# A change to a kernel

A Trainium2 kernel in raw Bass. Each change is traced through the code before it is run; then its result is given, and at the end why.

## The inputs

From the reference program:

~~~python
kernel_name = 'mk_adaln_d4_jaxref_r8_15a42c'
~~~

The reference program's inputs, by name, type and shape:

~~~text
L0_attn_x: float32 [16, 256, 256]
L0_attn_log_decay: float32 [16]
L0_attn_Wq: float32 [256, 256]
L0_attn_Wk: float32 [256, 256]
L0_attn_Wv: float32 [256, 256]
L0_attn_Wo: float32 [256, 256]
L0_attn_Wg1: float32 [256, 16]
L0_attn_Wg2: float32 [16, 256]
L0_attn_norm_w: float32 [256]
L0_ffn_lut: float32 [16]
L0_ffn_gate_idx: int32 [688, 256]
L0_ffn_up_idx: int32 [688, 256]
L0_ffn_down_idx: int32 [256, 688]
L0_c: float32 [16, 256]
L0_wmod: float32 [256, 1536]
L1_attn_Wq: float32 [256, 256]
L1_attn_Wk: float32 [256, 256]
L1_attn_Wv: float32 [256, 256]
L1_attn_Wo: float32 [256, 256]
L1_attn_lq1: float32 [8]
L1_attn_lk1: float32 [8]
L1_attn_lq2: float32 [8]
L1_attn_lk2: float32 [8]
L1_ffn_gate_w: float32 [8, 256]
L1_ffn_expert_w: float32 [8, 256, 256]
L1_ffn_expert_b: float32 [8, 256]
L1_c: float32 [16, 256]
L1_wmod: float32 [256, 1536]
L2_attn_B: float32 [128, 256]
L2_attn_C: float32 [256, 128]
L2_attn_D: float32 [256]
L2_ffn_weight: float32 [256, 256]
L2_ffn_lora_A: float32 [8, 16, 256]
L2_ffn_lora_B: float32 [8, 256, 16]
L2_ffn_router_w: float32 [8, 256]
L2_c: float32 [16, 256]
L2_wmod: float32 [256, 1536]
L3_attn_w_qkv: float32 [256, 768]
L3_attn_w_out: float32 [256, 256]
L3_attn_decay_param: float32 [16]
L3_ffn_select_weight: float32 [8, 256, 8]
L3_ffn_select_mean_diff: float32 [8, 256]
L3_ffn_imp_center: float32 [8]
L3_ffn_imp_slope: float32 [8]
L3_ffn_lora_update: float32 [8, 256, 8]
L3_ffn_lora_degen: float32 [8, 256, 8]
L3_ffn_bias_w: float32 [8, 256]
L3_ffn_debias_w: float32 [8, 256]
L3_c: float32 [16, 256]
L3_wmod: float32 [256, 1536]
~~~

## The kernel

This version passes the check below. Parts that the changes do not touch are left out, as marked.

~~~python
import math
from contextlib import ExitStack
import numpy as np
import concourse.bass as bass
from concourse import mybir
F32 = mybir.dt.float32
F32R = mybir.dt.float32r
BF16 = mybir.dt.bfloat16
I32 = mybir.dt.int32
ALU = mybir.AluOpType
ACT = mybir.ActivationFunctionType
AX = mybir.AxisListType
P = 128
B = 16
T = 256
TT = T // P
D = 256
KH = D // P
LAYERS = 4
SECTIONS = 6
LN_EPS = 1e-5
HEADS = 16
# ... lines 23 to 28 stand in the diff
QK_SCALE = (HD // 2) ** -0.5
LOW = -1e30
E = 8
NS = 64
LORA_SCALE = 2.0
PHASES = ["L0_attn", "L0_ffn", "L1_attn", "L1_ffn", "L2_attn", "L2_ffn", "L3_attn", "L3_ffn"]
class Idx:
    def __init__(self, reg, off):
        self.reg, self.off = reg, off
    def __add__(self, k):
        return Idx(self.reg, self.off + k)
    def __sub__(self, k):
        return Idx(self.reg, self.off - k)
    @property
    def n(self):
        return self.off if self.reg is None else self.reg + self.off
    @property
    def par(self):
        return self.off % 2
    @property
    def ok(self):
        return self.reg is not None or 0 <= self.off < B
class Sig:
    def __init__(self, sem, base, per):
        self.sem, self.base, self.per = sem, base, per
    def __call__(self, b, k=None):
        k = self.per if k is None else k
        if b.reg is None:
            v = self.base + self.per * b.off + k
            assert v > 0
            return self.sem, v
        return self.sem, b.reg * self.per + (self.base + self.per * b.off + k)
class Signals:
    def __init__(self, sig):
        self.stat_raw, self.stat, self.rstd_raw, self.rstd, self.xn = \
            sig("stat_raw"), sig("stat"), sig("rstd_raw"), sig("rstd"), sig("xn")
        self.xT, self.h, self.hfree, self.y, self.x = \
            sig("xT"), sig("h"), sig("hfree"), sig("y"), sig("x")
        self.acc, self.acc0, self.att, self.ax = \
            sig("acc"), sig("acc0"), sig("att"), sig("ax")
        self.bias_ps, self.clip, self.den_ps, self.e, self.ed = \
            sig("bias_ps"), sig("clip"), sig("den_ps"), sig("e"), sig("ed")
        self.ek, self.eq, self.g, self.gT, self.gT_ps = \
            sig("ek"), sig("eq"), sig("g"), sig("gT"), sig("gT_ps")
        self.gate, self.gate_ps, self.hid, self.hsq, self.ht = \
            sig("gate"), sig("gate_ps"), sig("hid"), sig("hsq"), sig("ht")
        self.htok_ps, self.k, self.k_ps, self.kg = sig("htok_ps"), sig("k"), sig("k_ps"), sig("kg")
        self.lcopy, self.logit_ps, self.mT, self.mT_ps, self.max = \
            sig("lcopy"), sig("logit_ps"), sig("mT"), sig("mT_ps"), sig("max")
        self.max_ps, self.mparts, self.ms, self.msplit, self.mx = \
            sig("max_ps"), sig("mparts"), sig("ms"), sig("msplit"), sig("mx")
        self.n_ps, self.num, self.o, self.oT, self.og = \
            sig("n_ps"), sig("num"), sig("o"), sig("oT"), sig("og")
        self.ogT, self.ogT_ps, self.oms, self.otok_ps, self.p_ps = \
            sig("ogT"), sig("ogT_ps"), sig("oms"), sig("otok_ps"), sig("p_ps")
        self.bits, self.leaf, self.tree = sig("bits"), sig("leaf"), sig("tree")
        self.parts, self.pick, self.picked, self.prob, self.pv = \
            sig("parts"), sig("pick"), sig("picked"), sig("prob"), sig("pv")
        self.q, self.q_ps, self.qs, self.rden = sig("q"), sig("q_ps"), sig("qs"), sig("rden")
        self.rl, self.rn, self.rn_raw, self.rt, self.scan = \
            sig("rl"), sig("rn"), sig("rn_raw"), sig("rt"), sig("scan")
        self.score, self.se_ps, self.split, self.sq, self.state = \
            sig("score"), sig("se_ps"), sig("split"), sig("sq"), sig("state")
        self.state_ps, self.sumk, self.tk, self.u, self.unit_ps = \
            sig("state_ps"), sig("sumk"), sig("tk"), sig("u"), sig("unit_ps")
        self.v, self.v_ps, self.wx, self.wx_ps, self.y1 = \
            sig("v"), sig("v_ps"), sig("wx"), sig("wx_ps"), sig("y1")
        self.kv = sig("kv")
        self.wide, self.wide_ps = sig("wide"), sig("wide_ps")
        self.h_hi, self.h_lo, self.hid_hi, self.hid_lo = sig("h_hi"), sig("h_lo"), sig("hid_hi"), sig("hid_lo")
        self.y_ps, self.z, self.zT_ps, self.zr, self.zz = \
            sig("y_ps"), sig("z"), sig("zT_ps"), sig("zr"), sig("zz")
def slots(eng, slot, first, steady, last):
    lo, hi = steady
    assert lo % 2 == 0 and hi % 2 == 0 and hi > lo
    for i in range(first, lo):
        slot(Idx(None, i))
    with eng.Fori(lo // 2, hi // 2) as r:
        slot(Idx(r * 2, 0))
        slot(Idx(r * 2, 1))
    for i in range(hi, last + 1):
        slot(Idx(None, i))
def layout(**inputs):
    a = {k: np.asarray(v) for k, v in inputs.items()}
    f = np.float32
    k = np.arange(P)
    two = lambda w: np.ascontiguousarray(w.reshape(KH, P, -1).transpose(1, 0, 2))
    out = {"x": a["L0_attn_x"].reshape(B, TT, P, D)}
    out["c"] = np.ascontiguousarray(np.stack([two(a[f"L{i}_c"].T) for i in range(LAYERS)], 1))
    out["wmod"] = np.stack([a[f"L{i}_wmod"] for i in range(LAYERS)])
    ident = np.eye(P, dtype=f)
    out["ident"] = ident
    for n in "qkvo":
        out[f"l0_w{n}"] = two(a[f"L0_attn_W{n}"])
    out["l0_wg1"], out["l0_wg2"] = two(a["L0_attn_Wg1"]), a["L0_attn_Wg2"]
    ld = a["L0_attn_log_decay"]
    out["l0_ld"] = ld
    out["l0_nw"] = np.ascontiguousarray(a["L0_attn_norm_w"].reshape(KH, P).T)
    age = np.arange(T)[None, :] - k[:, None]
    out["l0_age"] = np.maximum(age, 0).astype(f)
# ... lines 129 to 138 stand in the diff
    out["l2_d"] = np.ascontiguousarray(a["L2_attn_D"].reshape(KH, P).T)
    out["l3_wqkv"], out["l3_wo"] = two(a["L3_attn_w_qkv"]), two(a["L3_attn_w_out"])
    out["l3_dec"] = np.ascontiguousarray(np.repeat(a["L3_attn_decay_param"], HD).reshape(KH, P).T)
    out["l3_head"] = (k[:, None] // HD == np.arange(P // HD)[None, :]).astype(f)
    for n in "qkvo":
        w = a[f"L1_attn_W{n}"]
        if n in "qk":
            w = w.reshape(D, 8, KH, 2, 8).transpose(0, 2, 3, 4, 1).reshape(D, D)
        out[f"l1_w{n}"] = two(w)
    out["lam_v"] = np.stack([np.stack([a[f"L1_attn_lq{i}"], a[f"L1_attn_lk{i}"]]) for i in (1, 2)])
    bf = mybir.dt.np(BF16)
    low = np.where(age < 0, np.float32(LOW), np.float32(0))
    out["ident_b"] = ident.astype(bf)
    out["later4"] = np.ascontiguousarray(np.broadcast_to(low.T[:, None], (P, 4, P))).astype(bf)
    out["earlier4"] = np.ascontiguousarray(np.broadcast_to(low[:, None], (P, 4, P))).astype(bf)
    out["l1_we"] = np.ascontiguousarray(a["L1_ffn_expert_w"].reshape(E, KH, P, D).transpose(2, 1, 0, 3))
    out["l1_gw"], out["l1_eb"] = two(a["L1_ffn_gate_w"].T), a["L1_ffn_expert_b"]
    out["l2_la"], out["l2_w"] = two(a["L2_ffn_lora_A"].reshape(P, D).T), two(a["L2_ffn_weight"].T)
    out["l2_rw"] = two(a["L2_ffn_router_w"].T)
    out["l2_lb"] = np.ascontiguousarray(a["L2_ffn_lora_B"].transpose(0, 2, 1)).reshape(P, D)
    out["l2_sel"] = (np.arange(E)[:, None] == k[None, :] // (P // E)).astype(f)
    rows = lambda w: w.transpose(1, 0, 2).reshape(D, NS)
    out["l3_sw"] = two(rows(a["L3_ffn_select_weight"]))
    out["l3_up"] = two(np.concatenate([rows(a["L3_ffn_lora_update"]), np.zeros((D, E), f)], 1))
    out["l3_md"], out["l3_db"], out["l3_mdr"] = two(a["L3_ffn_select_mean_diff"].T), two(a["L3_ffn_debias_w"].T), a["L3_ffn_select_mean_diff"]
    out["l3_cs"] = np.stack([a["L3_ffn_imp_center"], a["L3_ffn_imp_slope"]], 1)
    out["l3_dg"] = np.concatenate([a["L3_ffn_lora_degen"].transpose(0, 2, 1).reshape(NS, D), a["L3_ffn_bias_w"]])
    blk = (np.arange(NS)[:, None] // (NS // E) == np.arange(E)[None, :]).astype(f)
    out["l3_blk"] = np.concatenate([blk, np.zeros((P - NS, E), f)])
    out["l3_own"] = np.concatenate([blk, np.zeros((E, E), f)])
    out["l3_e72"] = np.ascontiguousarray(np.concatenate([blk, np.eye(E, dtype=f)]).T)
    out["l3_tail"] = (np.arange(NS + E) >= NS).astype(f)[:, None]
    out["l3_one"] = np.ones((P, E), f)
    out["rank"] = np.broadcast_to(np.arange(E, 0, -1).astype(f), (P, TT, E)).copy()
    return {"in_" + k: v for k, v in out.items()}
def build(nc, ins, y_out, first=0, last=8):
    ctx = ExitStack()
    with ctx:
        def sem(name):
            return ctx.enter_context(nc.semaphore(name))
        taken = {}
        def sb(name, shape, dt=F32, stack=ctx):
            taken[stack] = taken.get(stack, 0) + math.prod(shape[1:]) * (2 if dt == BF16 else 4)
            return stack.enter_context(nc.sbuf_tensor(name, shape, dt))
        common = ["stat_raw", "stat", "rstd_raw", "rstd", "xn", "xT", "h", "hfree", "y", "x"]
        per_phase = {
            "L0_attn": {"q_ps": 1, "k_ps": 1, "v_ps": 1, "q": 1, "k": 1, "v": 1, "kg": 1,
                        "gate_ps": 1, "gate": 1, "score": 16, "prob": 16, "pv": 2, "oT": 1,
                        "otok_ps": 1, "u": 1, "sq": 1, "ms": 1, "rn_raw": 1, "rn": 1, "og": 1, "ogT_ps": 1, "ogT": 1,
                        "y_ps": 1, "bits": 1, "leaf": 1, "tree": 3, "pick": 1, "picked": 1},
            "L0_ffn": {"gate_ps": FT - 1, "gate": FT, "hid": FT, "hid_hi": FT, "hid_lo": FT, "h_hi": 1, "h_lo": 1, "y_ps": 1},
            "L1_ffn": {"logit_ps": 1, "lcopy": 1, "rt": 16, "ed": 1, "e": 1, "g": 1, "gT_ps": 1, "gT": 1,
                       "bias_ps": 1, "acc0": 1, "unit_ps": 7, "acc": 16, "h_hi": 1, "h_lo": 1},
            "L2_ffn": {"logit_ps": 1, "lcopy": 1, "rt": 16, "ed": 1, "e": 1, "g": 1, "gT_ps": 1, "gT": 1,
                       "wx_ps": 1, "wx": 1, "ax": 1, "y_ps": 1},
            "L1_attn": {"q_ps": 1, "k_ps": 1, "q": 1, "k": 1, "v": 1, "split": 4, "parts": 2, "max_ps": 24, "max": 24,
                        "msplit": 6, "mparts": 2, "mT_ps": 2, "mT": 2, "score": 24, "prob": 24, "pv": 4, "oT": 4,
                        "otok_ps": 4, "rl": 4, "u": 4, "att": 1, "sq": 1, "ms": 1, "rn_raw": 1, "rn": 1, "og": 1,
                        "ogT_ps": 1, "ogT": 1, "y_ps": 1},
            "L3_attn": {"q_ps": 1, "k_ps": 1, "q": 1, "k": 1, "eq": 1, "ek": 1, "v": 1, "kv": 1, "scan": 1, "sumk": 1,
                        "num": 1, "qs": 1, "den_ps": 1, "clip": 1, "rden": 1, "wide": 1, "wide_ps": 1, "o": 1,
                        "y_ps": 1},
            "L3_ffn": {"p_ps": 1, "htok_ps": 1, "hsq": 1, "sq": 1, "mx": 1, "ht": 1, "n_ps": 1, "zr": 3, "z": 1, "zT_ps": 1,
                       "tk": 7, "ed": 1, "e": 1, "g": 1, "oms": 1, "gT_ps": 1, "gT": 1, "se_ps": 1, "zz": 1, "y_ps": 1, "y1": 2},
            "L2_attn": {"state_ps": 1, "state": 1},
        }
        names = common + sorted({n for d in per_phase.values() for n in d})
        sems = {n: sem(n) for n in names}
        ga_in = [sem("ga_in0"), sem("ga_in1")]
        base = {n: 0 for n in names}
        sigs = []
        for p in range(first, last):
            per = {n: 1 for n in common} | per_phase.get(PHASES[p], {})
            sigs.append(Signals(lambda n: Sig(sems[n], base[n], per.get(n, 0))))
            for n, k in per.items():
                base[n] += B * k
        def ga_loaded(pl, b):
# ... lines 216 to 225 left out
        mod_sems = {n: sem("mod_" + n) for n in ("silu", "rows_ps", "col_ps", "col", "sign", "clip", "both", "ga")}
# ... lines 227 to 252 left out
        PS = ctx.enter_context(nc.psum_tensor("PS", [P, 8, 512], F32))
# ... lines 254 to 290 left out
        lut_lo = sb("lut_lo", [P, 2 * KH * INTER + FT * D])
        l2_dd_set = sem("l2_dd_set")
        ffn_size = max(taken[w] for w in taken if w is not ctx)
        beyond = ffn_size - 4 * (2 * KH * INTER + FT * D)
# ... lines 295 to 307 left out
        SLICE = (2 * KH * INTER + FT * D) // B
        l0_idx = sb("l0_idx", [P, B, SLICE], I32, work)
# ... lines 310 to 330 left out
        gate = wbuf("l0_gate", [P, TT, D])
# ... lines 332 to 357 left out
        before = l0a_size + 512 - 4 * (6 * T + 4 * FT * T + 4 * KH * T)
        work = ExitStack()
        sb("before", [P, before // 4], F32, work)
        act_sb, hid = wbuf("l0f_act", [P, T], 3), wbuf("l0f_hid", [P, T], 3)
        hid_parts = wbuf("l0f_hid_parts", [P, 2, FT, T])
        l0_h_parts = wbuf("l0_h_parts", [P, 2, KH, T])
        lut_hi = sb("lut_hi", [P, 2 * KH * INTER + FT * D], F32, work)
# ... lines 365 to 417 left out
        def ln_apply(dve, pl, s, b):
# ... lines 419 to 421 left out
            for t in range(TT):
                last_ = dve.tensor_scalar(xn[b.par][:, t, :], xb(b)[:, t, :], mv[b.par][:, t, 0:1],
                                          rs[b.par][:, t:t + 1], ALU.subtract, ALU.mult)
            last_.then_inc(s.xn.sem, 1)
        def ln_transpose(pe, pl, s, b):
# ... lines 427 to 429 left out
            for kh in range(KH):
                for t in range(TT):
                    last_ = pe.transpose(PS[:, 0, kh * T + t * P:kh * T + (t + 1) * P],
                                         xn[b.par][:, t, kh * P:(kh + 1) * P], ident[:, :])
            last_.then_inc(s.xT.sem, 1)
        def modulate(act, pl, s, b):
# ... lines 436 to 439 left out
            for kh in range(KH):
                last_ = act.activation(hT[b.par][:, kh, :], PS[:, 0, kh * T:(kh + 1) * T], ACT.Identity,
# ... lines 442 to 491 left out
        def mod_tensor(pe):
            pe.wait_ge(const_in, 16 * n_const)
            pe.wait_ge(M["silu"], 1)
            for i in range(LAYERS):
                w = wmod[i][:, :, :].rearrange("p k (s d) -> p k s d", s=SECTIONS)
                pe.wait_ge(wmod_in[i], 16)
                for kh in range(KH):
                    last_ = pe.matmul(PS[0:B, 1 + i, :], scT[:, i, kh, :], w[:, kh, 2:SECTIONS:3, :],
# ... lines 500 to 503 left out
                for sub in range(2):
                    for c in range(2):
                        for m in range(KH):
                            at = ((sub * 2 + c) * KH + m) * B
                            for kh in range(KH):
                                last_ = pe.matmul(PS[:, 5 + i % 3, at:at + B], w[:, kh, 3 * sub + c, m * P:(m + 1) * P], scT[:, i, kh, :],
# ... lines 510 to 513 left out
        def mod_scalar(act):
            act.wait_ge(const_in, 16 * n_const)
            act.activation(scT[:, :, :, :], cT[:, :, :, :], ACT.Silu).then_inc(M["silu"], 1)
# ... lines 517 to 520 left out
        def mod_vector(dve):
            for i in range(LAYERS):
                dve.wait_ge(M["rows_ps"], i + 1)
                g = PS[0:B, 1 + i, :].rearrange("p (s d) -> p s d", s=2)
# ... lines 525 to 527 left out
                dve.tensor_scalar(twice, g, 0.0, 2.0, ALU.is_ge, ALU.mult).then_inc(M["both"], 1)
# ... lines 529 to 534 left out
                dve.wait_ge(M["both"], i + 1)
                dve.scalar_tensor_tensor(g_out[i][:, :, :], twice, -1.0, size, ALU.add, ALU.mult).then_inc(M["ga"], 1)
                dve.wait_ge(M["col_ps"], i + 1)
                cols = PS[:, 5 + i % 3, 0:8 * B].rearrange("p (s c k) -> p s c k", s=2, c=2)
# ... lines 539 to 554 left out
        def bank(i, rows=P):
            return PS[0:rows, i, :]
        JOBS = [(m, r, first_) for m in range(KH) for first_ in (True, False) for r in range(4)]
        N_JOBS = len(JOBS)
        def l0a_tensor(pe, pl, s):
# ... lines 560 to 568 left out
            def project_q(b):
                pe.wait_ge(*s.h(b))
                if (b - 1).ok:
                    pe.wait_ge(*s.gate(b - 1))
# ... lines 573 to 589 left out
            def project_g1(b):
                pe.wait_ge(*s.k(b))
                for kh in range(KH):
                    last_ = pe.matmul(PS[0:HD, 2, 0:T], l0_wg1[:, kh, :], hT[b.par][:, kh, :], start=kh == 0, stop=kh == 1)
# ... lines 594 to 619 left out
            def values(b, m):
# ... lines 621 to 625 left out
                for kt in range(TT):
                    for side in range(2):
                        for r in range(4):
                            o = PS[32 * r:32 * r + 32, 7, m * T + kt * P:(m + 1) * T]
# ... lines 630 to 695 left out
        def l0a_scalar(act, pl, s):
# ... lines 697 to 707 left out
            def slot(i):
                c, d = i - 1, i - 2
                if i.ok:
# ... lines 711 to 713 left out
                    for side in range(2):
                        last_ = act.activation(qT[i.par][:, :, side, :], bank(1).rearrange("p (m t) -> p m t", m=KH), ACT.Silu,
# ... lines 716 to 719 left out
                if i.ok:
                    act.wait_ge(*s.k_ps(i))
                    act.activation(kT[i.par][:, :, :].rearrange("p k t -> p (k t)"), bank(2), ACT.Silu).then_inc(s.k.sem, 1)
# ... lines 723 to 725 left out
                    act.activation(vpad[i.par][:, :, :, 0:4:3, :].rearrange("p t n a e -> p (t n) a e"),
                                   bank(1).rearrange("p (n a e) -> p n a e", a=2, e=HD), ACT.Silu).then_inc(s.v.sem, 1)
# ... lines 728 to 730 left out
                    act.activation(g1T[i.par][:, :], PS[0:HD, 2, 0:T], ACT.Copy).then_inc(s.kg.sem, 1)
# ... lines 732 to 742 left out
                if i.ok:
# ... lines 744 to 746 left out
                    act.activation(gate[i.par][:, :, :].rearrange("p t d -> p (t d)"), bank(1), ACT.Tanh, scale=0.5)\
                       .then_inc(s.gate.sem, 1)
# ... lines 749 to 753 left out
        def l0a_vector(dve, pl, s):
# ... lines 755 to 760 left out
            dve.tensor_tensor(l0_step[:, :], pairs[:, :, 1], pairs[:, :, 0], ALU.subtract).then_inc(setup["lut_step"], 1)
            def bits(b):
                if not (b - 1).ok:
                    dve.wait_ge(idx_in, 16)
                for n in range(4):
                    last_ = dve.tensor_scalar(l0_bits[:, n, :], l0_idx[:, bass.ds(b.n, 1), :].rearrange("p a n -> p (a n)"), 1 << n, None,
                                              ALU.bitwise_and)
                last_.then_inc(s.bits.sem, 1)
            def choose(b, level):
# ... lines 770 to 775 left out
                both = l0_tree[:, :, :].rearrange("p (j a k) n -> p j a k n", a=2, k=1 << level - 1)
                dve.copy_predicated(both[:, :, 0, 0, :], l0_bits[:, level, :].unsqueeze(1).broadcast_to([P, n, SLICE]),
                                    both[:, :, 1, 0, :]).then_inc(s.tree.sem, 1)
            def chosen_hi(b):
# ... lines 780 to 782 left out
                split_hi(dve, lut_slice(lut_hi, b), l0_tree[:, 0, :]).then_inc(s.pick.sem, 1)
# ... lines 784 to 795 left out
                                          l0_decay[:, h:h + 2, 0:P], ALU.mult).then_inc(s.prob.sem, 1)
            def slot(i):
                c, d = i - 1, i - 2
                if d.ok:
                    dve.wait_ge(*s.otok_ps(d))
                    dve.wait_ge(*s.gate(d))
                    if (d - 1).ok:
                        dve.wait_ge(*s.sq(d - 1))
                        dve.wait_ge(*s.og(d - 1))
                    dve.scalar_tensor_tensor(u_sb[:, :, :].rearrange("p t d -> p (t d)"),
                                             gate[d.par][:, :, :].rearrange("p t d -> p (t d)"), 1.0, bank(2),
                                             ALU.add, ALU.mult).then_inc(s.u.sem, 1)
                if c.ok:
                    decayed(c, range(0, 4))
                if d.ok:
                    mean_square(d)
                if c.ok:
                    decayed(c, range(4, 8))
                ahead(ln_apply, dve, pl, i, 1)
                if c.ok:
                    choose(c, 1)
                    decayed(c, range(8, 12))
                    choose(c, 2)
                    decayed(c, range(12, 16))
                    choose(c, 3)
                if i.reg is None and i.off == 0:
                    dve.wait_ge(setup["decay"], 1)
                    dve.wait_ge(ga_scr, 16 * LAYERS)
                ahead(ln_stats, dve, pl, i, 2)
                if c.ok:
                    chosen_hi(c)
                if i.ok:
                    bits(i)
                if d.ok:
                    dve.wait_ge(*s.y_ps(d))
                    gated(dve, pl, s, d, bank(2).rearrange("p (t d) -> p t d", t=TT))
            def mean_square(b):
                dve.wait_ge(*s.sq(b))
                if (b - 1).ok:
                    dve.wait_ge(*s.og(b - 1))
                dve.tensor_reduce(ms_sb[:, :], sq_sb[:, :, :].rearrange("p t (h e) -> p (t h) e", e=HD), AX.X, ALU.add)\
                   .then_inc(s.ms.sem, 1)
            slots(dve, slot, -2, LOOP0, B + 1)
        def lut_slice(to, b):
            return to[:, :].rearrange("p (b n) -> p b n", b=B)[:, bass.ds(b.n, 1), :].rearrange("p a n -> p (a n)")
        def l0a_pool(pool, pl, s):
            memory_free(pool, pl)
            def chosen_lo(b):
                pool.wait_ge(*s.pick(b))
                pool.tensor_tensor(lut_slice(lut_lo, b).bitcast(F32R), l0_tree[:, 0, :], lut_slice(lut_hi, b), ALU.subtract)\
                    .then_inc(s.picked.sem, 1)
            def group_norm(b):
                pool.wait_ge(*s.ms(b))
                pool.tensor_tensor(ms_sb[:, :], ms_sb[:, :], eps_sum[:, 0:TT * HEADS], ALU.add).then_inc(s.rn_raw.sem, 1)
                pool.wait_ge(*s.rn_raw(b))
                pool.tensor_tensor(ms_sb[:, :], ms_sb[:, :], half[:, 0:TT * HEADS], ALU.pow).then_inc(s.rn.sem, 1)
                pool.wait_ge(*s.rn(b))
                if (b - 1).ok:
                    pool.wait_ge(*s.ogT_ps(b - 1))
                pool.tensor_tensor(og_sb[:, :, :].rearrange("p t (h e) -> p (t h) e", e=HD),
                                   u_sb[:, :, :].rearrange("p t (h e) -> p (t h) e", e=HD),
                                   ms_sb[:, :].unsqueeze(2).broadcast_to([P, TT * HEADS, HD]), ALU.mult).then_inc(s.og.sem, 1)
            def slot(i):
                c, d = i - 1, i - 2
                if (i - 3).ok:
                    add_to_x(pool, pl, s, i - 3)
                ahead(ln_rstd, pool, pl, i, 1)
                if d.ok:
                    pool.wait_ge(*s.u(d))
                    pool.tensor_tensor(sq_sb[:, :, :], u_sb[:, :, :], u_sb[:, :, :], ALU.mult).then_inc(s.sq.sem, 1)
                    group_norm(d)
                if c.ok:
                    chosen_lo(c)
            slots(pool, slot, -1, LOOP0, B + 2)
        def split_hi(dve, out, x):
            return dve.tensor_copy(out.bitcast(F32R), x)
        def matmul3(pe, out, a, b_, start, stop):
            terms = ((a[0], b_[0]), (a[0], b_[1]), (a[1], b_[0]))
# ... lines 874 to 883 stand in the diff
            def slot(i):
                if i.ok:
                    pe.wait_ge(*s.h_lo(i))
                    for m in range(FT):
                        r = rows_of(m)
                        if m >= 3:
# ... lines 890 to 899 stand in the diff
                            last_.then_inc(s.gate_ps.sem, 1)
                        if m == (1 if i.reg is None and i.off == B - 1 else 2):
                            ahead(ln_transpose, pe, pl, i, 1)
                        if i.reg is None and i.off == B - 1:
                            for n in {2: (0,), 3: (1,), 5: (2, 3)}.get(m, ()):
                                l1a_first_projection(pe, sigs[pl + 1], n)
                else:
                    ahead(ln_transpose, pe, pl, i, 1)
                if (i - 1).ok:
                    b = i - 1
                    pe.wait_ge(*s.hid_lo(b))
# ... lines 911 to 921 stand in the diff
            if m == FT - 1:
                eng.wait_ge(*s.hfree(b))
            else:
                eng.wait_ge(*s.gate_ps(b, m + 1))
        def l0f_scalar(act, pl, s):
            memory_free(act, pl)
            def slot(i):
                if i.ok:
                    for m in range(FT):
                        r = rows_of(m)
                        l0f_wait_gu(act, s, i, m)
                        if m >= 3:
# ... lines 934 to 940 stand in the diff
                            l1a_first_eviction(act, sigs[pl + 1], m - 3)
                    if i.reg is None and i.off == B - 1:
                        l1a_first_eviction(act, sigs[pl + 1], 2)
                        further(modulate, act, pl + 1, 1)
                else:
                    ahead(modulate, act, pl, i, 1)
            slots(act, slot, -1, (4, 14), B - 1)
        def l0f_vector(dve, pl, s):
            memory_free(dve, pl)
            def high_bits(b):
                dve.wait_ge(*s.h(b))
                if (b - 2).ok:
                    dve.wait_ge(*s.hfree(b - 2))
                split_hi(dve, l0_h_parts[b.par][:, 0], hT[b.par][:, :, :]).then_inc(s.h_hi.sem, 1)
            high_bits(Idx(None, 0))
            def slot(i):
                ahead(ln_stats, dve, pl, i, 2)
                if not i.ok:
                    ahead(ln_apply, dve, pl, i, 1)
                if i.ok:
                    for m in range(FT):
                        r = rows_of(m)
                        dve.wait_ge(*s.gate(i, m + 1))
                        if m >= 3:
# ... lines 965 to 978 stand in the diff
                            further(ln_apply, dve, pl + 1, 1)
                if (i - 1).ok:
                    dve.wait_ge(*s.y_ps(i - 1))
                    gated(dve, pl, s, i - 1, bank(4).rearrange("p (t d) -> p t d", t=TT))
            slots(dve, slot, -2, (4, 14), B)
        def l0f_pool(pool, pl, s):
            memory_free(pool, pl)
            def low_bits(b):
                pool.wait_ge(*s.h_hi(b))
                pool.tensor_tensor(l0_h_parts[b.par][:, 1].bitcast(F32R), hT[b.par][:, :, :], l0_h_parts[b.par][:, 0], ALU.subtract)\
                    .then_inc(s.h_lo.sem, 1)
            def slot(i):
                ahead(ln_rstd, pool, pl, i, 2)
# ... lines 992 to 1000 stand in the diff
                            l1a_split(pool, sigs[pl + 1], Idx(None, 0), 5 - m, 2 * m - 8)
                elif (i + 1).ok:
                    low_bits(i + 1)
                if (i - 1).ok:
                    add_to_x(pool, pl, s, i - 1)
                if i.reg is None and 0 <= i.off < 4 and pl + 1 < len(sigs):
                    l1a_pads(pool, i.off)
            slots(pool, slot, -2, (4, 14), B)
        def l3a_tensor(pe, pl, s):
            psum_free(pe, pl)
            pe.wait_ge(w_in[6], 16 * len(weights[6]))
            def project(b, n, done, free):
                if (b - 1).ok:
                    pe.wait_ge(*free(b - 1))
                for m in range(KH):
                    for kh in range(KH):
                        last_ = pe.matmul(bank(1 + n)[:, m * T:(m + 1) * T],
                                          l3_wqkv[:, kh, n * D + m * P:n * D + (m + 1) * P],
                                          hT[b.par][:, kh, :], start=kh == 0, stop=kh == 1)
                last_.then_inc(done.sem, 1)
            def denominators(b):
                pe.wait_ge(*s.qs(b))
                if (b - 1).ok:
                    pe.wait_ge(*s.clip(b - 1))
                for t in range(TT):
                    for m in range(KH):
                        at = t * HEADS + m * (P // HD)
                        last_ = pe.matmul(bank(6)[:, at:at + P // HD], l3_qs[:, m, t * P:(t + 1) * P], l3_head[:, :],
                                          start=True, stop=True)
                last_.then_inc(s.den_ps.sem, 1)
            def wide_T(b):
                pe.wait_ge(*s.wide(b))
                if (b - 1).ok:
                    pe.wait_ge(*s.o(b - 1))
                for m in range(KH):
                    for t in range(TT):
                        last_ = pe.transpose(bank(4)[:, m * T + t * P:m * T + (t + 1) * P],
                                             l3_wide[:, t, m * P:(m + 1) * P], ident[:, :])
                last_.then_inc(s.wide_ps.sem, 1)
            def out(b):
                pe.wait_ge(*s.o(b))
                if (b - 1).ok:
                    pe.wait_ge(*s.y(b - 1))
                for t in range(TT):
                    for kh in range(KH):
                        last_ = pe.matmul(bank(5)[:, t * D:(t + 1) * D], l3_num[b.par][:, kh, t * P:(t + 1) * P],
                                          l3_wo[:, kh, :], start=kh == 0, stop=kh == 1)
                last_.then_inc(s.y_ps.sem, 1)
            def slot(i):
                if i.ok:
                    pe.wait_ge(*s.h(i))
                    project(i, 0, s.q_ps, s.q)
                    project(i, 1, s.k_ps, s.k)
                if (i - 1).ok:
                    denominators(i - 1)
                if i.ok:
                    project(i, 2, s.hfree, s.v)
                ahead(ln_transpose, pe, pl, i, 1)
                if (i - 2).ok:
                    out(i - 2)
                if (i - 1).ok:
                    wide_T(i - 1)
            slots(pe, slot, -1, (6, 14), B + 1)
        def l3a_scalar(act, pl, s):
            memory_free(act, pl)
            act.wait_ge(w_in[6], 16 * len(weights[6]))
            act.activation(l3_dec[:, :], l3_dec[:, :], ACT.Exp, scale=-1.0).then_inc(setup["dexp"], 1)
            def elu_parts(i, n, ps, done):
                act.wait_ge(*ps(i))
                if (i - 1).ok:
                    act.wait_ge(*(s.q, s.k)[n](i - 1))
                act.activation(l3_r[n][:, :], bank(1 + n), ACT.Relu)
                act.activation(l3_e[n][:, :], bank(1 + n), ACT.Exp).then_inc(done.sem, 1)
            def widen(b):
                act.wait_ge(*s.rden(b))
                if (b - 1).ok:
                    act.wait_ge(*s.wide_ps(b - 1))
# ... lines 1078 to 1185 left out
        def route(dve, pl, s, b):
# ... lines 1187 to 1199 left out
            dve.tensor_tensor(rt_d[:, :], rt_m[:, 1, :], rt_m[:, 0, :], ALU.subtract).then_inc(s.ed.sem, 1)
# ... lines 1201 to 1213 left out
        def gates_T(pe, pl, s, b, bk):
# ... lines 1215 to 1217 left out
            for t in range(TT):
                last_ = pe.transpose(PS[0:E, bk, t * P:(t + 1) * P], rt_g[b.par][:, t, :], ident[:, :])
            last_.then_inc(s.gT_ps.sem, 1)
        def gates_T_copy(act, pl, s, b, bk):
            act.wait_ge(*s.gT_ps(b))
            act.activation(rt_gT[:, :], PS[0:E, bk, 0:T], ACT.Copy).then_inc(s.gT.sem, 1)
# ... lines 1224 to 1240 left out
        def l1f_weights(dve, pl, s):
# ... lines 1242 to 1250 left out
            dve.tensor_tensor(we_lo[:, :, :, :].bitcast(F32R), l1_we[:, :, :, :], we_hi[:, :, :, :], ALU.subtract).then_inc(setup["we_lo"], 1)
# ... lines 1252 to 1257 left out
        def l1f_low_bits(pool, s, b):
            pool.wait_ge(*s.h_hi(b))
            pool.tensor_tensor(h_parts[b.par][:, 1].bitcast(F32R), hT[b.par][:, :, :], h_parts[b.par][:, 0], ALU.subtract)\
# ... lines 1261 to 1435 left out
        def l2f_vector(dve, pl, s):
            memory_free(dve, pl)
            def slot(i):
# ... lines 1439 to 1449 left out
                if b.ok:
                    dve.wait_ge(*s.y_ps(b))
                    gated(dve, pl, s, b, PS[:, 3 + 2 * b.par:5 + 2 * b.par, 0:D])
            slots(dve, slot, -2, (4, 14), B)
        def l3f_tensor(pe, pl, s):
            psum_free(pe, pl)
            pe.wait_ge(w_in[7], 16 * len(weights[7]))
            for kh in range(KH):
                pe.matmul(PS[0:NS, 7, 0:E], l3_sw[:, kh, :], l3_md[:, kh, :], start=kh == 0, stop=kh == 1)
            for kh in range(KH):
                last_ = pe.matmul(PS[0:NS + E, 7, 8:8 + E], l3_up[:, kh, :], l3_db[:, kh, :], start=kh == 0, stop=kh == 1)
            last_.then_inc(setup["f_ps"], 1)
            pe.wait_ge(setup["f_set"], 1)
            def slot(i):
                h = hT[i.par]
                if i.ok:
# ... lines 1466 to 1468 left out
                    for kh in range(KH):
                        pe.matmul(PS[0:NS, 1, 0:T], l3_sw[:, kh, :], h[:, kh, :], start=kh == 0, stop=kh == 1)
                    for kh in range(KH):
                        last_ = pe.matmul(PS[0:NS + E, 1, T:2 * T], l3_up[:, kh, :], h[:, kh, :], start=kh == 0, stop=kh == 1)
# ... lines 1473 to 1483 left out
                if (i - 2).ok:
# ... lines 1485 to 1488 left out
                    pe.matmul(PS[0:NS + E, 7, 0:T], l3_e72[:, :], rt_gT[:, :], start=True, stop=True).then_inc(s.se_ps.sem, 1)
# ... lines 1490 to 1507 left out
                if i.ok:
# ... lines 1509 to 1511 left out
                    pe.matmul(PS[0:E, 3, 0:T], l3_blk[:, :], l3_sq[:, :], start=True, stop=True)
                    for kh in range(KH):
                        pe.matmul(PS[0:E, 3, T:2 * T], l3_one[:, :], l3_hsq[:, kh, :], start=kh == 0, stop=False)
                    for kh in range(KH):
                        last_ = pe.matmul(PS[0:E, 3, T:2 * T], l3_m2[:, kh, :], h[:, kh, :], start=False, stop=kh == 1)
                    last_.then_inc(s.hfree.sem, 1)
            slots(pe, slot, -1, (4, 14), B + 1)
        def l3f_scalar(act, pl, s):
            memory_free(act, pl)
            act.wait_ge(setup["f_set"], 1)
            def slot(i):
                if i.ok:
# ... lines 1524 to 1528 left out
                    act.activation(l3_sq[0:NS, :], PS[0:NS, 1, 0:T], ACT.Square, bias=l3_c1[:, 0:1]).then_inc(s.sq.sem, 1)
# ... lines 1530 to 1533 left out
                if i.ok:
                    if (i - 2).ok:
                        act.wait_ge(*s.zz(i - 2))
                    act.activation(l3_mx[i.par][:, :], PS[0:NS + E, 1, T:2 * T], ACT.Identity, bias=l3_c0[:, 0:1])\
# ... lines 1538 to 1545 left out
        def l3f_vector(dve, pl, s):
# ... lines 1547 to 1551 left out
            dve.tensor_tensor(l3_g1[:, :], PS[0:NS, 7, 0:E], l3_blk[0:NS, :], ALU.mult)
            dve.tensor_tensor(l3_g0[:, :], PS[0:NS + E, 7, 8:8 + E], l3_own[:, :], ALU.mult)
# ... lines 1554 to 1562 left out
            def slot(i):
                ahead(ln_apply, dve, pl, i, 1)
                if (i - 1).ok:
                    b = i - 1
                    dve.wait_ge(*s.hfree(b))
                    dve.tensor_scalar(l3_n[:, :], PS[0:E, 3, T:2 * T], l3_md2[:, 0:1], None, ALU.add).then_inc(s.zr.sem, 1)
# ... lines 1569 to 1571 left out
                    dve.tensor_tensor(l3_n[:, :], l3_n[:, :], PS[0:E, 3, 0:T], ALU.mult).then_inc(s.zr.sem, 1)
# ... lines 1573 to 1575 left out
                    dve.tensor_scalar(l3_z[:, :], l3_n[:, :], l3_cs[:, 0:1], l3_cs[:, 1:2], ALU.subtract, ALU.mult).then_inc(s.z.sem, 1)
# ... lines 1577 to 1583 left out
                if (i - 2).ok:
# ... lines 1585 to 1588 left out
                    dve.tensor_tensor(l3_zz[:, :], PS[0:NS + E, 7, 0:T], l3_mx[b.par][:, :], ALU.mult).then_inc(s.zz.sem, 1)
# ... lines 1590 to 1657 left out
        def l1a_split(pool, s, b, c, n):
            hi, mid, lo = (qk_parts[b.par][:, a, c, :] for a in range(3))
            pool.wait_ge(*(s.k if c else s.q)(b))
            pool.tensor_tensor(qk_rest[:, c, :], qk32[:, c, :], hi, ALU.subtract).then_inc(s.split.sem, 1)
# ... lines 1662 to 1664 left out
            pool.tensor_tensor(lo, qk_rest[:, c, :], mid, ALU.subtract).then_inc(s.parts.sem, 1)
        left = {}
        def l1a_tensor(pe, pl, s):
# ... lines 1668 to 1726 left out
            def max_T(b, half_):
                pe.wait_ge(*s.mparts(b, half_ + 1))
                to = PS[:, 0, :].bitcast(BF16)
# ... lines 1730 to 1776 left out
            def values(b, o):
# ... lines 1778 to 1782 left out
                for pr in range(2):
                    for kt in range(TT):
                        for j in range(4):
                            v = l1_vpad[b.par][:, kt, 4 * o + j, :]
                            to = PS[32 * j:32 * j + 32, 7, pr * T:(pr + 1) * T]
# ... lines 1788 to 1832 left out
            def slot(i):
# ... lines 1834 to 1873 left out
                tail(i, 0)
                if d.ok:
                    values(d, 3)
                tail(i, 1)
# ... lines 1878 to 1892 left out
                tail(i, 2)
# ... lines 1894 to 1905 left out
            def tail(i, n):
# ... lines 1907 to 1910 left out
        def l1a_scalar(act, pl, s):
# ... lines 1912 to 1915 left out
            def copy_maxT(b, half_):
# ... lines 1917 to 1919 left out
                act.activation(maxT[half_][:, :], PS[0:48, 0, :].bitcast(BF16)[:, 0:T], ACT.Copy).then_inc(s.mT.sem, 1)
# ... lines 1921 to 1985 left out
        def l1a_vector(dve, pl, s):
# ... lines 1987 to 1994 left out
            dve.scalar_tensor_tensor(lam[:, 2:3], lam[:, 1:2], LAMBDA_INIT, lam[:, 0:1], ALU.subtract, ALU.subtract)\
# ... lines 1996 to 2017 left out
            def subtract(b):
# ... lines 2019 to 2021 left out
                pair = l1_t[:, :, :, :].rearrange("p q (o two j) e -> p (q o) two (j e)", two=2, j=4)
# ... lines 2023 to 2037 left out
            def slot(i):
# ... lines 2039 to 2054 left out
                if d.ok:
                    by_token(d)
                    subtract(d)
# ... lines 2058 to 2084 left out
        def l1a_pool(pool, pl, s):
# ... lines 2086 to 2089 left out
            def split_max(b, half_):
# ... lines 2091 to 2101 left out
                pool.tensor_tensor(rest, m, part(0), ALU.subtract).then_inc(s.msplit.sem, 1)
# ... lines 2103 to 2105 left out
                pool.tensor_tensor(part(2), rest, part(1), ALU.subtract).then_inc(s.mparts.sem, 1)
# ... lines 2107 to 2164 left out
        def l2a_tensor(pe, pl, s):
# ... lines 2166 to 2168 left out
            def slot(i):
                b = i
                if b.ok:
# ... lines 2172 to 2174 left out
                    for kh in range(KH):
                        last_ = pe.matmul(PS[:, 1, 0:T], l2_b[:, kh, :], hT[b.par][:, kh, :], start=kh == 0, stop=kh == 1)
                    last_.then_inc(s.state_ps.sem, 1)
                ahead(ln_transpose, pe, pl, i, 1)
                if b.ok:
# ... lines 2180 to 2182 left out
                    for t in range(TT):
                        o = PS[:, 2 + b.par, t * D:(t + 1) * D]
# ... lines 2185 to 2190 left out
        def l2a_scalar(act, pl, s):
            memory_free(act, pl)
            def slot(i):
                if i.ok:
# ... lines 2195 to 2197 left out
                    act.activation(l2_st[i.par][:, :], PS[:, 1, 0:T], ACT.Tanh).then_inc(s.state.sem, 1)
                ahead(modulate, act, pl, i, 1)
            slots(act, slot, -1, (2, 14), B - 1)
        def l2a_vector(dve, pl, s):
# ... lines 2202 to 2206 left out
            def slot(i):
                ahead(ln_stats, dve, pl, i, 2)
                ahead(ln_apply, dve, pl, i, 1)
                if i.ok:
                    dve.wait_ge(*s.hfree(i))
                    gated(dve, pl, s, i, PS[:, 2 + i.par, :].rearrange("p (t d) -> p t d", t=TT))
# ... lines 2213 to 2246 left out
        def _(sp):
# ... lines 2248 to 2263 left out
            if first == 0:
                sp.wait_ge(M["col_ps"], LAYERS)
                sp.dma_start(l0_idx[:, :, :], ins["l0_idx"].rearrange("p (b n) -> p b n", b=B)).then_inc(idx_in, 16)
# ... lines 2267 to 2335 left out
~~~

## The check

Each version is built for the chip and then run in the instruction-level simulator with its race detector on. The run must end, and the outputs must be finite and agree with the reference within bounds. A version can fail by a data race, a semaphore race, a deadlock, NaN or inf, wrong values, a read of memory that it has not written, or a refusal by the build. The simulator fills memory that was never written with NaN and refuses most reads of bytes that still belong to an earlier tile.

## Change 1, to the kernel above

~~~diff
--- before.py
+++ after.py
@@ -23,6 +23,7 @@
 HD = D // HEADS
 INTER = 688
 FT = -(-INTER // P)
+TAIL = P // 2
 LUT = 16
 EPS_DEN = 1e-6
 LAMBDA_INIT = 0.8 - 0.6 * math.exp(-0.3 * 12)
@@ -129,10 +130,12 @@
     out["causal"] = (age >= 0).astype(f)
     out["l0_side"] = (k[:, None] // HD % 2 == np.arange(2)[None, :]).astype(f)
     age = age[:, 0:P]
-    pad = np.zeros((FT * P - INTER, D), np.int32)
-    down = np.concatenate([a["L0_ffn_down_idx"].T, pad]).reshape(FT, P, D).transpose(1, 0, 2)
-    out["l0_idx"] = np.concatenate([two(a["L0_ffn_gate_idx"].T).reshape(P, -1), two(a["L0_ffn_up_idx"].T).reshape(P, -1),
-                                    down.reshape(P, -1)], 1)
+    tail = np.arange(INTER - TAIL, INTER)
+    order = np.concatenate([np.arange((FT - 1) * P) % INTER, tail, tail])
+    down = np.ascontiguousarray(a["L0_ffn_down_idx"].T)[order].reshape(FT, P, D).transpose(1, 0, 2)
+    up = a["L0_ffn_up_idx"].T
+    both = two(np.concatenate([a["L0_ffn_gate_idx"].T, up[:, INTER - TAIL:], up[:, 0:INTER - TAIL]], 1))
+    out["l0_idx"] = np.concatenate([both.reshape(P, -1), down.reshape(P, -1)], 1)
     out["l0_lut"] = a["L0_ffn_lut"]
     out["l2_b"] = two(a["L2_attn_B"].T)
     out["l2_c"] = np.ascontiguousarray(a["L2_attn_C"].T)
@@ -874,10 +877,11 @@
             for n, (x, y) in enumerate(terms):
                 last_ = pe.matmul(out, x.bitcast(F32R), y.bitcast(F32R), start=start and n == 0, stop=stop and n == 2)
             return last_
-        gate_w = [w[:, 0:KH * INTER].rearrange("p (k n) -> p k n", k=KH) for w in (lut_hi, lut_lo)]
-        up_w = [w[:, KH * INTER:2 * KH * INTER].rearrange("p (k n) -> p k n", k=KH) for w in (lut_hi, lut_lo)]
+        both_w = [w[:, 0:2 * KH * INTER].rearrange("p (k n) -> p k n", k=KH) for w in (lut_hi, lut_lo)]
+        gate_w = [w[:, :, 0:INTER] for w in both_w]
+        up_w = [w[:, :, INTER + TAIL:2 * INTER] for w in both_w]
         down_w = [w[:, 2 * KH * INTER:].rearrange("p (m d) -> p m d", m=FT) for w in (lut_hi, lut_lo)]
-        rows_of = lambda m: min(P, INTER - m * P)
+        rows_of = lambda m: TAIL if m == FT - 1 else min(P, INTER - TAIL - m * P)
         def l0f_tensor(pe, pl, s):
             psum_free(pe, pl)
             pe.wait_ge(*sigs[pl - 1].picked(Idx(None, B - 1)))
@@ -890,10 +894,15 @@
                             pe.wait_ge(*s.hid(i, m - 2))
                         elif (i - 1).ok:
                             pe.wait_ge(*s.hid(i - 1, m + 4))
-                        for n, w in enumerate((gate_w, up_w)):
+                        if m == FT - 1:
                             for kh in range(KH):
-                                last_ = matmul3(pe, PS[0:r, 1 + m % 3, n * T:(n + 1) * T], [x[:, kh, m * P:m * P + r] for x in w],
+                                last_ = matmul3(pe, PS[:, 1 + m % 3, 0:T], [x[:, kh, INTER - TAIL:INTER + TAIL] for x in both_w],
                                                 [l0_h_parts[i.par][:, c, kh, :] for c in range(2)], kh == 0, kh == 1)
+                        else:
+                            for n, w in enumerate((gate_w, up_w)):
+                                for kh in range(KH):
+                                    last_ = matmul3(pe, PS[0:r, 1 + m % 3, n * T:(n + 1) * T], [x[:, kh, m * P:m * P + r] for x in w],
+                                                    [l0_h_parts[i.par][:, c, kh, :] for c in range(2)], kh == 0, kh == 1)
                         if m == FT - 1:
                             last_.then_inc(s.hfree.sem, 1)
                         else:
@@ -911,11 +920,14 @@
                     if (b - 1).ok:
                         pe.wait_ge(*s.y(b - 1))
                     for t in range(TT):
-                        for m in range(FT):
+                        for m in range(FT - 1):
                             r = rows_of(m)
                             last_ = matmul3(pe, bank(4)[:, t * D:(t + 1) * D],
                                             [hid_parts[b.par][0:r, c, m, t * P:(t + 1) * P] for c in range(2)],
-                                            [x[0:r, m, :] for x in down_w], m == 0, m == FT - 1)
+                                            [x[0:r, m, :] for x in down_w], m == 0, False)
+                        for n, w in ((P, down_w[0]), (TAIL, down_w[1])):
+                            last_ = pe.matmul(bank(4)[:, t * D:(t + 1) * D], hid_parts[b.par][0:n, 0, FT - 1, t * P:(t + 1) * P].bitcast(F32R),
+                                              w[0:n, FT - 1, :].bitcast(F32R), start=False, stop=n == TAIL)
                     last_.then_inc(s.y_ps.sem, 1)
             slots(pe, slot, -1, (4, 14), B)
         def l0f_wait_gu(eng, s, b, m):
@@ -934,7 +946,8 @@
                             act.wait_ge(*s.hid(i, m - 2))
                         elif (i - 1).ok:
                             act.wait_ge(*s.hid(i - 1, m + 4))
-                        act.activation(act_sb[m % 3][0:r, :], PS[0:r, 1 + m % 3, 0:T], ACT.Silu).then_inc(s.gate.sem, 1)
+                        at = TAIL if m == FT - 1 else 0
+                        act.activation(act_sb[m % 3][at:at + r, :], PS[0:r, 1 + m % 3, 0:T], ACT.Silu).then_inc(s.gate.sem, 1)
                         if m == (1 if i.reg is None and i.off == B - 1 else 2):
                             ahead(modulate, act, pl, i, 1)
                         if i.reg is None and i.off == B - 1 and m in (3, 4):
@@ -965,14 +978,22 @@
                             dve.wait_ge(*s.hid_lo(i, m - 2))
                         elif (i - 1).ok:
                             dve.wait_ge(*s.hid_lo(i - 1, m + 4))
-                        dve.tensor_tensor(hid[m % 3][0:r, :], act_sb[m % 3][0:r, :], PS[0:r, 1 + m % 3, T:2 * T],
-                                          ALU.mult).then_inc(s.hid.sem, 1)
+                        if m == FT - 1:
+                            act_, up_ = act_sb[m % 3][TAIL:P, :], PS[TAIL:P, 1 + m % 3, 0:T]
+                        else:
+                            act_, up_ = act_sb[m % 3][0:r, :], PS[0:r, 1 + m % 3, T:2 * T]
+                        dve.tensor_tensor(hid[m % 3][0:r, :], act_, up_, ALU.mult).then_inc(s.hid.sem, 1)
                         if m == 0 and (i - 2).ok:
                             dve.wait_ge(*s.y_ps(i - 2))
                         if m == 0:
                             ahead(ln_apply, dve, pl, i, 1)
                         dve.wait_ge(*s.hid(i, m + 1))
                         split_hi(dve, hid_parts[i.par][0:r, 0, m, :], hid[m % 3][0:r, :]).then_inc(s.hid_hi.sem, 1)
+                        if m == FT - 1:
+                            dve.wait_ge(*s.hid_hi(i, FT))
+                            dve.wait_ge(*s.hid_lo(i, FT - 1))
+                            dve.tensor_tensor(hid_parts[i.par][TAIL:P, 0, m, :].bitcast(F32R), hid[m % 3][0:r, :],
+                                              hid_parts[i.par][0:r, 0, m, :], ALU.subtract).then_inc(s.hid_lo.sem, 1)
                         if m == 4 and (i + 1).ok:
                             high_bits(i + 1)
                         if m == 2 and i.reg is None and i.off == B - 1:
@@ -992,9 +1013,10 @@
                 if i.ok:
                     for m in range(FT):
                         r = rows_of(m)
-                        pool.wait_ge(*s.hid_hi(i, m + 1))
-                        pool.tensor_tensor(hid_parts[i.par][0:r, 1, m, :].bitcast(F32R), hid[m % 3][0:r, :], hid_parts[i.par][0:r, 0, m, :],
-                                           ALU.subtract).then_inc(s.hid_lo.sem, 1)
+                        if m < FT - 1:
+                            pool.wait_ge(*s.hid_hi(i, m + 1))
+                            pool.tensor_tensor(hid_parts[i.par][0:r, 1, m, :].bitcast(F32R), hid[m % 3][0:r, :], hid_parts[i.par][0:r, 0, m, :],
+                                               ALU.subtract).then_inc(s.hid_lo.sem, 1)
                         if m == 4 and (i + 1).ok:
                             low_bits(i + 1)
                         if m >= 4 and i.reg is None and i.off == B - 1:
~~~

### Trace

1. Hunks in order.
   - Constants: `TAIL = P // 2` = 64.
   - `layout`: `down` rows are reordered, and gate and up columns are joined into one `both` block in `l0_idx`.
   - PE views: `both_w`, `gate_w`, `up_w` and `rows_of` over `lut_hi`/`lut_lo`.
   - PE gate/up: for m=5, one joint product into `PS[:, 3, 0:T]`.
   - PE down: the m=5 term becomes two matmuls into bank 4.
   - ACT: m=5 writes `act_sb[2][64:128]`.
   - DVE: m=5 reads partitions 64 to 127, and a new subtract writes `hid_parts[..][64:128, 0, 5]` and increments `hid_lo`.
   - Pool: the m=5 subtract and its `hid_hi` wait are gone.

2. Do the row counts still cover 688 channels? FT is 6. `rows_of` gives 128 for m=0..3, min(128, 624-512)=112 for m=4, and 64 for m=5. The sum is 512+112+64=688, with channels 624..687 in the tail.

3. Is the index array the same size and in the right order? `both` has 688+64+624=1376 columns, and `two` makes [128, 2, 1376], which is 2752 per partition, equal to 2*KH*INTER. `down` has 640+64+64=768 rows, so 6*128, or 1536 per partition. The total of 4288 is 16 slices of 268, as before. Block m=4 holds channels 512..639 and rows 0:112 are used, so 512..623. Block 5 holds the tail on partitions 0:64 and again on 64:128. `np.arange(640) % 688` does not wrap.

4. Do the weight views match? `both_w` splits the first 2752 into k=2, n=1376, the order in which the data was laid out. Gate is 0:688. Up channels 0..623 stand at 752:1376, which is `INTER + TAIL:2 * INTER`. For m=4 the slice is 512:624 of 624, in bounds. The tail slice 624:752 is gate 624..687 followed by up 624..687, 128 columns. Thus PSUM partitions 0:64 hold gate and 64:128 hold up.

5. PSUM reuse on bank 3. PE at m=5 waits `s.hid(i, m - 2)`, which is hid(i,3), the DVE read of the m=2 up half; that read waited on ACT's gate. In the next trip m=2 waits `hid(i - 1, m + 4)`, which is hid 6, incremented by the new DVE product. ACT waits `hfree` at m=5, the semaphore that PE still increments. ACT and DVE read different quadrants, and DVE also waits `s.gate(i, m + 1)`. No bank conflict arises.

6. Operand legality for the moved partitions. ACT reads PSUM from 0 and writes SBUF from 64. DVE reads `act_sb[m % 3][TAIL:P, :]` and `PS[TAIL:P, 3, 0:T]`, both starting at 64, one SBUF and one PSUM, and writes `hid[2][0:64]`. The subtract reads `hid[2][0:64]` and `hid_parts[..][0:64, 0, 5]`, both starting in quadrant 0, so the Trainium skill's VectorE hang condition (two SBUF inputs starting in different quadrants) is not met. Its output starts at 64. The skill's held model treats input and output start quadrants separately and states no ban on their differing. All starts are multiples of 32 with 64 rows.

7. Is the same-engine read after write guarded? The skill says VectorE's pipeline flush does not protect such a read. The product is followed by `dve.wait_ge(*s.hid(i, m + 1))` and the split by `dve.wait_ge(*s.hid_hi(i, FT))`. Both inputs of the subtract have landed.

8. `hid_lo` now has two incrementing engines. For i=0, Pool raises it to 1..5, DVE waits `hid_lo(i, FT - 1)` = 5 and then raises it to 6. Pool's 7th needs hid_hi(1,1) = 7, produced by a DVE split that is later on the same queue than the subtract. VectorE is strict FIFO, and the split's completion increment follows; DVE's m=0 work for i=1 also stands behind semaphore waits. Could 6 be reached by Pool instead? Not without hid_hi 7. For i=8 the values are 48+5=53, then 54, then 55, with the same chain; for i=15 they are 95 and 96. Each value has one origin.

9. Does the new DVE wait close a cycle? DVE at m=5 needs Pool's m=4 increment, which needs hid_hi(i,5), issued by DVE in its m=4 pass. Pool issues that subtract before `low_bits(i + 1)`. Pool enters slot i after `add_to_x` for i-2, whose y comes from `gated` in DVE's slot i-1. At i=15 Pool's `l1a_split` waits on next-phase `k` only after hid_lo 95 has been incremented. There is no back edge. Without the m=5 Pool step, `l1a_split` for c=0 carries its own wait on `s.q`.

10. Buffer reuse. The new bytes `hid_parts[par][64:128, 0, 5]` were last read by PE for i-2; DVE waits `s.y_ps(i - 2)` at m=0. `hid[2]` is rewritten at m=2 of i+1 after `hid_lo(i - 1, m + 4)` = 6, the DVE subtract itself. At m=5 it waits hid_lo(i,3), Pool's read of m=2. `act_sb[2]` is guarded by hid(i,3) and hid(i-1,6).

11. PE down product. It waits `s.hid_lo(b)` = 6(b+1), raised by DVE after Pool's fifth, so all the high parts and all the low parts have landed. For m=5, K=128 multiplies [hid_hi; hid_lo] by [down_hi; down_hi], and K=64 multiplies hid_hi by down_lo from partitions 0:64. That is exactly the three terms of `matmul3`. The low half was written through `.bitcast(F32R)` and the high half by `split_hi`, so both have the rounded dtype. `start` is True only at m=0, and `stop` falls on the last matmul. The t=0 group is finished before t=1 clears bits, so no partial sum is lost.

12. Unwritten bytes? Rows 112:128 at m=4 are not read by any printed line. Row range 64:128 at m=5 is read only from slot 0, and written there. `lut_lo` and `lut_hi` are filled over all 16 slices, including the former padding, before PE's `picked` wait. The bodies of `memory_free` and `l1a_first_projection` are left out, so their waits cannot be checked.

13. Weighing. No fault follows from the printed lines. The riskiest new access is the DVE write into partitions 64:128 of the high plane with its shared `hid_lo` count; it is closed by `dve.wait_ge(*s.hid_lo(i, FT - 1))` together with the `y_ps(i - 2)` wait. Remaining doubt lies in unseen phase-boundary waits and in how the detector treats two engines incrementing one semaphore. The forecast is that the version passes.

Verdict before the run: it passes the check (chance of passing: 86 in 100).

### Result

The version passed the check. It also gave the right result on a Trainium2 chip.

## Why change 1 passed

A near version failed with a data race:

~~~text
RaceCondition: Serialization hazard (Pool instruction with Q7 core 4 writing SBUF partitions 64-79 then Pool instruction with Q7 core 0 writing SBUF partitions 64-79): the earlier instruction is Pool instruction #153 and engine Pool is only synchronized with Pool instructions through #150 when the current instruction issues; two Q7 cores both reading, or both writing, the same 16 SBUF partitions at the same time can corrupt data and hang the Pool engine (seen on trn2 hardware). Make the Pool engine wait for the earlier instruction's completion before it issues the current one.
Earlier instruction:
[cut]
~~~

From that version to this one:

~~~diff
--- before.py
+++ after.py
@@ -990,4 +990,9 @@
                         dve.wait_ge(*s.hid(i, m + 1))
                         split_hi(dve, hid_parts[i.par][0:r, 0, m, :], hid[m % 3][0:r, :]).then_inc(s.hid_hi.sem, 1)
+                        if m == FT - 1:
+                            dve.wait_ge(*s.hid_hi(i, FT))
+                            dve.wait_ge(*s.hid_lo(i, FT - 1))
+                            dve.tensor_tensor(hid_parts[i.par][TAIL:P, 0, m, :].bitcast(F32R), hid[m % 3][0:r, :],
+                                              hid_parts[i.par][0:r, 0, m, :], ALU.subtract).then_inc(s.hid_lo.sem, 1)
                         if m == 4 and (i + 1).ok:
                             high_bits(i + 1)
@@ -1009,8 +1014,8 @@
                     for m in range(FT):
                         r = rows_of(m)
-                        pool.wait_ge(*s.hid_hi(i, m + 1))
-                        low = hid_parts[i.par][TAIL:P, 0, m, :] if m == FT - 1 else hid_parts[i.par][0:r, 1, m, :]
-                        pool.tensor_tensor(low.bitcast(F32R), hid[m % 3][0:r, :], hid_parts[i.par][0:r, 0, m, :],
-                                           ALU.subtract).then_inc(s.hid_lo.sem, 1)
+                        if m < FT - 1:
+                            pool.wait_ge(*s.hid_hi(i, m + 1))
+                            pool.tensor_tensor(hid_parts[i.par][0:r, 1, m, :].bitcast(F32R), hid[m % 3][0:r, :], hid_parts[i.par][0:r, 0, m, :],
+                                               ALU.subtract).then_inc(s.hid_lo.sem, 1)
                         if m == 4 and (i + 1).ok:
                             low_bits(i + 1)
~~~

The easiest place to break was the low half of block m=5, which must land on partitions 64 to 127 (`TAIL:P`) while its inputs start at partition 0.

The near version did that subtract on Pool. By the message, core 4 of an earlier Pool instruction writes partitions 64-79, then core 0 of a later one writes the same. Cores are counted from the operand's start, so core 0 of an output at `TAIL:P` owns 64-79. The earlier instruction is likely `low_bits(i + 1)` or the m=4 subtract; the message names no source line. Pool's only wait there, `hid_hi(i, m + 1)`, orders it after DVE, not after its own last instructions. The rule comes from the message, and the Trainium skill's GPSIMD page agrees that consecutive Pool instructions are no barrier between cores.

This version guards Pool with `if m < FT - 1:`, so every low-part subtract left there starts at partition 0, and DVE runs `dve.tensor_tensor(hid_parts[i.par][TAIL:P, 0, m, :]...`. The move comes with `dve.wait_ge(*s.hid_lo(i, FT - 1))`: it puts Pool's count 5 before DVE's 6. Without it, PE's wait for 6 would still need all six increments (not run).

The trace in hindsight. The forecast was right. Steps 8 and 9 decided it: the shared `hid_lo` count (5 then 6, 53 then 54, 95 then 96) recounts correctly, and the new wait closes no cycle. Step 6 cleared the new operands on DVE, but no step asked why the subtract left Pool or how Pool cores follow the start partition, so the main risk was met without being named.

Step 12 holds if its "slot 0" is read as the high plane, index 0 of `hid_parts`: rows 64 to 127 of block 5 are written and read only there.

The pass settles for the checker the doubts in steps 12 and 13 about left-out waits and two engines raising one semaphore.

To carry over. When a Pool instruction's output is moved to another start partition, count its cores from that start and check that Pool waits for its earlier instructions on those partitions. If the work moves to another engine instead, check that the shared semaphore's increments stay ordered wherever a wait counts only part of them.
